# A change to a kernel

A Trainium2 kernel in raw Bass. Each change is traced through the code before it is run; then its result is given, and at the end why.

## The kernel

This version passes the check below. Parts that the changes do not touch are left out, as marked.

~~~python
from contextlib import ExitStack
import concourse.bass as bass
from concourse import mybir
P = 128
F32 = mybir.dt.float32
F32R = mybir.dt.float32r
BF16 = mybir.dt.bfloat16
F16 = mybir.dt.float16
I32 = mybir.dt.int32
U32 = mybir.dt.uint32
U8 = mybir.dt.uint8
ALU = mybir.AluOpType
ACT = mybir.ActivationFunctionType
AX = mybir.AxisListType
B, S, D = 4, 512, 512
QT = S // P
T = B * QT
KC = D // P
TOK = B * S
# ... lines 20 to 22 left out
class State:
# ... lines 24 to 37 left out
    def sems(self, *names):
        return [self.sem(n) for n in names]
def tensors(nc, stack):
    def sb(name, shape, dt):
        return stack.enter_context(nc.sbuf_tensor(name, shape, dt))
    def ps(name, shape, dt=F32):
        return stack.enter_context(nc.psum_tensor(name, shape, dt))
    return sb, ps
def reached(eng, sem, count):
    if not (isinstance(count, int) and count <= 0):
        eng.wait_ge(sem, count)
def setup(st, x_in):
    st.x_in = x_in
def layer0_attention(st, *args):
    st.l0_args = args
class Preparation:
    def __init__(self, st, loads, jobs, fills):
        self.st, self.loads, self.jobs, self.fills, self.banks = st, loads, jobs, fills, []
# ... lines 56 to 60 left out
        for dst, src in self.loads:
# ... lines 62 to 65 left out
    def turn(self, pe, j):
        sources, hi, lo = self.jobs[j]
# ... lines 68 to 78 left out
    def view(self, j):
        sources, hi, lo = self.jobs[j]
# ... lines 81 to 87 left out
    def take_hi(self, act, j):
        v, hi, lo = self.view(j)
# ... lines 90 to 93 left out
    def take_lo(self, dve, j):
        v, hi, lo = self.view(j)
        if j == 0 and self.fills:
            dve.wait_ge(self.filled, len(self.fills))
        dve.wait_ge(self.hi_done, j + 1)
        dve.tensor_tensor(lo, v, hi.bitcast(F32), ALU.subtract).then_inc(self.lo_done, 1)
# ... lines 100 to 120 left out
def norm_to_features(st, name, loads=(), jobs=(), fills=()):
    nc = st.nc
    R = 4
# ... lines 124 to 126 left out
    with ExitStack() as stack:
        sb, ps = tensors(nc, stack)
# ... lines 129 to 182 left out
def project(st, name, wT_hi, wT_lo, bias, kinds, q_dram, k_dram, v, vh):
# ... lines 184 to 194 left out
    with ExitStack() as stack:
        sb, ps = tensors(nc, stack)
        hi = [sb(f"{name}_hi{s}", [P, S], F32R) for s in range(2)]
        lo = [sb(f"{name}_lo{s}", [P, S], F32R) for s in range(2)]
# ... lines 199 to 201 left out
        with nc.Block() as block:
# ... lines 203 to 230 left out
            def _(act):
                act.sem_inc(vT_ready, 2)
                with act.Fori(0, B) as b:
                    for f in range(NT):
                        act.wait_ge(projected, b * NT + f + 1)
                        if f >= NQK:
                            n = f - NQK
                            act.wait_ge(v_turned, b * NV + n + 3 - V_LAG)
                            act.activation(vT[n % 2][:], bank[f % 2][:], ACT.Identity,
                                           bias=bias[:, f:f + 1]).then_inc(vT_ready, 1)
                        else:
                            act.wait_ge(stored[f % 2], 32 * (b * in_slot[f % 2] + f // 2) + 32)
                            act.activation(hi[f % 2][:], bank[f % 2][:], ACT.Identity,
                                           bias=bias[:, f:f + 1]).then_inc(hi_done, 1)
# ... lines 245 to 276 left out
class PairAttention:
    R = 6
    def __init__(self, st, stack, name, q_dram, k_dram, v, per_head, out):
        self.st, self.q_dram, self.k_dram, self.v, self.per_head, self.out = st, q_dram, k_dram, v, per_head, out
        self.NP = B * NH // 2
        self.STK, self.W, self.KN = 3 * HD, 2 * HD, 2 if per_head else 1
        self.add = out is st.x
        self.maxed, self.max_read, self.ms_ready, self.mrow_turned, self.mrow_ready, self.scored, self.exp_done = \
# ... lines 285 to 290 left out
        sb, ps = tensors(st.nc, stack)
# ... lines 292 to 306 left out
    def rounds(self, eng, body):
        R, NP = self.R, self.NP
# ... lines 309 to 317 left out
    def late(self, p, n):
# ... lines 319 to 325 left out
        for dst, part, src in ((self.qs[s], 0, q_src[0]), (self.ks[s], 2, k_src[0])):
# ... lines 327 to 349 left out
    def max_rows(self, pe, p, s):
        pe.wait_ge(self.ms_ready, p + 1)
# ... lines 352 to 374 left out
    def turn(self, pe, p):
        pe.wait_ge(self.oT_ready, p + 1)
        pe.wait_ge(self.mrow_ready, 2 * self.NP if self.late(p, 2) else 2 * (p + 3))
# ... lines 378 to 382 left out
    def tensor(self, pe):
        R = self.R
# ... lines 385 to 438 left out
    def take_oT(self, act, p):
        act.wait_ge(self.weighed, p + 1)
        reached(act, self.turned, p)
        act.activation(self.oT[:], self.o_bank[:], ACT.Copy).then_inc(self.oT_ready, 1)
# ... lines 443 to 461 left out
    def split_max(self, dve, p, s):
# ... lines 463 to 468 left out
        dve.tensor_scalar(m[:, :, :, 0:1], top, -1.0, None, ALU.mult).then_inc(self.max_hi_done, 1)
        dve.wait_ge(self.max_hi_done, p + 1)
        dve.scalar_tensor_tensor(m[:, :, :, 1:2], top, -1.0, m[:, :, :, 0:1].bitcast(F32), ALU.mult,
                                 ALU.subtract).then_inc(self.ms_ready, 1)
# ... lines 473 to 475 left out
    def normalise(self, dve, p):
        dve.wait_ge(self.turned, p + 1)
        dve.reciprocal(self.rden[:], self.o4[:, :, :, HD:HD + 1]).then_inc(self.rden_done, 1)
# ... lines 479 to 481 left out
        dve.tensor_tensor(self.on[:] if self.add else self.dest(p), self.o4[:, :, :, 0:HD],
                          self.rden[:].to_broadcast([P, QT, 2, HD]), ALU.mult).then_inc(self.o_read, 1)
# ... lines 484 to 535 left out
    sb, _ = tensors(st.nc, st.ctx)
    st.x = sb("x_res", [P, T, D], F32)
    st.ident = sb("ident", [P, P], F32)
    st.ident_r = sb("ident_r", [P, P], F32R)
def features(st, stack, name):
    st.xT_hi = sb_tensor(st.nc, stack, f"{name}_xT_hi", [P, KC, TOK], F32R)
    st.xT_lo = sb_tensor(st.nc, stack, f"{name}_xT_lo", [P, KC, TOK], F32R)
def column(v):
    return v.rearrange("(p a) -> p a", a=1)
class Ring:
    def __init__(self, st, name, banks, jobs):
        self.st, self.banks, self.jobs = st, banks, jobs
        self.turned, self.hi_done, self.lo_done = st.sems(f"{name}_turned", f"{name}_hi_done", f"{name}_lo_done")
    def turn(self, pe, j):
        sources, hi, lo = self.jobs[j]
# ... lines 551 to 558 left out
    def view(self, j):
        sources, hi, lo = self.jobs[j]
        v = self.banks[j % len(self.banks)][0:sources[0].shape[1], 0:sum(s.shape[0] for s in sources)]
        return v if len(hi.shape) == 2 else v.rearrange("p (a b) -> p a b", a=hi.shape[1])
    def take_hi(self, act, j):
        act.wait_ge(self.turned, j + 1)
        act.activation(self.jobs[j][1], self.view(j), ACT.Copy).then_inc(self.hi_done, 1)
    def take_lo(self, dve, j):
        sources, hi, lo = self.jobs[j]
        dve.wait_ge(self.hi_done, j + 1)
        dve.tensor_tensor(lo, self.view(j), hi.bitcast(F32), ALU.subtract).then_inc(self.lo_done, 1)
class Norm:
    def __init__(self, st, stack, name, xn):
        sb, _ = tensors(st.nc, stack)
        self.st, self.xn, self.links, self.groups = st, xn, 0, {}
        self.bn = sb(f"{name}_bn", [P, T, 6], F32)
        self.mv = sb(f"{name}_mv", [P, 7, T], F32)
        self.chain, self.var_ready, self.std_ready, self.xn_ready = st.sems(
# ... lines 577 to 595 left out
    def root(self, act, g, tiles):
        act.wait_ge(self.var_ready, g + 1)
        act.activation(self.mv[:, 2, tiles], self.mv[:, 1, tiles], ACT.Sqrt).then_inc(self.std_ready, 1)
# ... lines 599 to 603 left out
    def normalise(self, dve, t):
        dve.tensor_scalar(self.xn[t % len(self.xn)], self.st.x[:, t, :], self.mv[:, 3, t:t + 1], self.mv[:, 4, t:t + 1],
                          ALU.mult, ALU.add).then_inc(self.xn_ready, 1)
def batch_tiles(b):
    return slice(b * QT, (b + 1) * QT)
def project_and_attend(st, Wq_w, Wq_b, Wk_w, Wk_b, Wv_w, Wv_b):
    nc, x_in = st.nc, st.x_in
    NF = KC + 1
# ... lines 612 to 614 left out
    st.carried = ExitStack()
    with ExitStack() as under:
        wT_hi, wT_lo = (sb_tensor(nc, under, f"l0_wT_{part}", [P, KC, NW], F32R) for part in ("hi", "lo"))
    later = sb_tensor(nc, st.carried, "fa_raw", [P, 2 * KC * NW])
    st.fa_raw = (later[:, 0:T * C].rearrange("p (t c) -> p t c", t=T),
                 later[:, T * C:T * C + 2 * C].rearrange("p (n c) -> p n c", n=2))
    ctx_in, fa_Wq, fa_Wk = st.fa_inputs
    with ExitStack() as stack:
        sb, _ = tensors(nc, stack)
        v = sb("l0_v", [P, T, 1, HD], F32)
        features(st, stack, "l0")
        bias = sb("l0_bias", [P, NF], F32)
# ... lines 627 to 649 left out
        x_loaded = st.sems(*(f"x_loaded_{b}" for b in range(B)))
        w_loaded, zeroed, made, ident_r_made = st.sems("w_loaded", "ident_zeroed", "ident_made", "ident_r_made")
        projected, kv_ready, klo_done, hi_done, lo_done, v_turned, v_read = st.sems(
            "projected", "kv_ready", "klo_done", "hi_done", "lo_done", "v_turned", "v_read")
        k_stored, fa_loaded = st.sems("k_stored", "fa_loaded")
        q_stored = st.sems(*(f"q_stored_{f}" for f in range(KC)))
        with nc.Block() as block:
# ... lines 657 to 697 left out
            def _(pool):
                pool.memset(st.ident[:], 0.0).then_inc(zeroed, 1)
# ... lines 700 to 772 left out
            def _(act):
                def take(b, f):
# ... lines 775 to 785 left out
                    act.activation(k_hi[:], src[0:HD, :], ACT.Identity, bias=bias[0:HD, KC:NF]).then_inc(kv_ready, 1)
# ... lines 787 to 801 left out
            def _(dve):
# ... lines 803 to 828 left out
                dve.tensor_copy(st.ident_r[:], st.ident[:]).then_inc(ident_r_made, 1)
# ... lines 830 to 858 left out
        sb, _ = tensors(st.nc, stack)
# ... lines 860 to 866 left out
    st.fa_inputs = ctx_in, Wq, Wk
    st.stage(project_and_attend, *st.l0_args)
    mix_by_context(st, bq, bk)
def mix_by_context(st, bq, bk):
    nc = st.nc
    assert S == D
    with ExitStack() as stack:
        sb, ps = tensors(nc, stack)
# ... lines 875 to 879 left out
        bias = sb("fa_bias", [P, 2], F32)
# ... lines 881 to 884 left out
        hi = [sb(f"fa_hi{n}", [P, S], F32R) for n in range(2)]
        lo = [sb(f"fa_lo{n}", [P, S], F32R) for n in range(2)]
# ... lines 887 to 894 left out
        turn = [ps(f"fa_turn{n}", [P, 512]) for n in range(3)]
        b_loaded, worked, work_read, hi_done, scored, nmax_ready, exp_done, rden_done, prob_ready = st.sems(
# ... lines 897 to 924 left out
        with nc.Block() as block:
            @block.sync
            def _(sp):
                for n, vec in enumerate((bq, bk)):
                    sp.dma_start(bias[:, n:n + 1], column(vec), allow_slow_non_contiguous=True).then_inc(b_loaded, 16)
                sp.wait_ge(b_loaded, 32)
            @block.tensor
            def _(pe):
# ... lines 933 to 980 left out
                for b in range(B):
                    more = b + 1 < B
# ... lines 983 to 1003 left out
            def _(act):
                def take_qk(b, n):
# ... lines 1006 to 1008 left out
                    act.activation(hi[n][:], work[n][:], ACT.Identity, bias=bias[:, n:n + 1]).then_inc(hi_done, 1)
                def exponentials(b):
                    for q in range(QT):
                        act.wait_ge(nmax_ready, QT * b + q + 1)
                        act.activation(prob[b % 2][:, q, :], energy[(QT * b + q) % 3][:], ACT.Exp,
                                       bias=nmax[:, q:q + 1], accum_out=den[:, q:q + 1]).then_inc(exp_done, 1)
                def normalise(b):
                    act.wait_ge(rden_done, b + 1)
                    for q in range(QT):
                        act.activation(prob[b % 2][:, q, :], prob[b % 2][:, q, :], ACT.Identity,
                                       scale=rden[:, q:q + 1]).then_inc(prob_ready, 1)
# ... lines 1020 to 1031 left out
                for b in range(B):
                    more = b + 1 < B
# ... lines 1034 to 1050 left out
            def _(dve):
# ... lines 1052 to 1061 left out
                def invert(b):
                    dve.wait_ge(exp_done, QT * (b + 1))
                    reached(dve, prob_ready, QT * b)
                    dve.reciprocal(rden[:], den[:]).then_inc(rden_done, 1)
# ... lines 1066 to 1079 left out
                for c in range(CC):
                    ring.take_lo(dve, at["w", c])
# ... lines 1082 to 1088 left out
                for b in range(B):
                    more = b + 1 < B
                    for q in range(3):
                        ring.take_lo(dve, at["x", b, q])
                    if more:
                        take_qk(b + 1, 0)
                    ring.take_lo(dve, at["x", b, 3])
                    ring.take_lo(dve, at["a", b, 0])
                    if more:
                        take_qk(b + 1, 1)
                    for k in range(1, QT):
                        ring.take_lo(dve, at["a", b, k])
                    if more:
# ... lines 1102 to 1115 left out
def turn_scales(nc, st, scale, gate_up_scales, down_scales, weights):
    NC = scale.shape[2]
    with ExitStack() as stack:
        sb, ps = tensors(nc, stack)
        s16 = sb("ffn_s16", [KC, 2 * NC * P], F16)
        d16 = sb("ffn_d16", [NC, D], F16)
        s32 = sb("ffn_s32", [KC, 2 * NC * P], F32)
        d32 = sb("ffn_d32", [NC, D], F32)
        norm_to_features(st, "ffn", [(s16[:], gate_up_scales), (d16[:], down_scales)] + weights)
        gu_bank, dn_bank = ps("ffn_gu_scales", [P, 512]), ps("ffn_dn_scales", [P, 512])
        s32_ready, s_turned = st.sems("s32_ready", "s_turned")
        with nc.Block() as block:
            @block.tensor
            def _(pe):
                pe.wait_ge(s32_ready, 2)
                for f in range(2 * NC):
                    pe.matmul(gu_bank[:, f * KC:(f + 1) * KC], s32[:, f * P:(f + 1) * P], st.ident[0:KC, 0:KC],
                              start=True, stop=True)
                for o in range(KC):
                    last = pe.matmul(dn_bank[:, o * NC:(o + 1) * NC], d32[:, o * P:(o + 1) * P], st.ident[0:NC, 0:NC],
                                     start=True, stop=True)
                last.then_inc(s_turned, 1)
            @block.vector
            def _(dve):
                dve.tensor_copy(s32[:], s16[:]).then_inc(s32_ready, 1)
                dve.tensor_copy(d32[:], d16[:]).then_inc(s32_ready, 1)
                dve.wait_ge(s_turned, 1)
                gu = gu_bank[:, 0:2 * NC * KC].rearrange("p (n c k) -> p c n k", n=2, k=KC)
# ... lines 1144 to 1150 stand in the diff
    NC = I // P
    WORDS = D // 8
    MAG, SIGN, BASE = 7 << 22, 1 << 31, 124 << 23
    with ExitStack() as stack:
        sb, ps = tensors(nc, stack)
        features(st, stack, "ffn")
        packed = sb("ffn_packed", [P, 2 * NC, WORDS], I32)
        dpacked = sb("ffn_dpacked", [P, KC, I // 8], I32)
        scale = sb("ffn_scale", [P, 2, NC, 3, KC], F32)
        csc = sb("ffn_csc", [P, 2, 3 * KC], F32)
        turn_scales(nc, st, scale, gate_up_scales, down_scales,
                    [(packed[:], gate_up_packed.rearrange("(f p) w -> p f w", p=P)),
                     (dpacked[:], down_packed.rearrange("(o p) w -> p o w", p=P))])
        mag = sb("ffn_mag", [P, 3, D], I32)
        sgn = sb("ffn_sgn", [P, 3, D], I32)
# ... lines 1166 to 1189 stand in the diff
                    body(2 * j + s, s)
            for c in range(NC // 2 * 2, NC):
                body(c, c % 2)
# ... lines 1193 to 1204 stand in the diff
                    last.then_inc(turned, 1)
                def gate_up(c, s, b, n, m0, m1):
                    bank = (g_bank, u_bank)[n][b % 2]
                    if m0 == 0:
                        pe.wait_ge(h_ready if n else silu_done, B * c + b + 1)
                    passes = [(w[s][:, n, k, :], x[:, k, b * S:(b + 1) * S]) for k in range(KC)
                              for w, x in ((gu_hi, st.xT_hi), (gu_hi, st.xT_lo), (gu_lo, st.xT_hi))]
                    for m in range(m0, m1):
                        last = pe.matmul(bank[:], *passes[m], start=(m == 0), stop=(m == 3 * KC - 1))
                    if m1 == 3 * KC:
                        last.then_inc(gu_done, 1)
                def down(c, s, b, t):
# ... lines 1217 to 1250 stand in the diff
                    turn_weights(0, n)
                chunk(0, 0)
                with pe.Fori(0, (NC - 2) // 2) as j:
                    chunk(2 * j + 1, 1)
# ... lines 1255 to 1278 stand in the diff
                    act.wait_ge(gu_done, 2 * u + 1)
                    act.wait_ge(h_ready, u + 1)
                    act.activation(sl[b % 2][:], g_bank[b % 2][:], ACT.Silu).then_inc(silu_done, 1)
                def take_h(c, b):
                    u = B * c + b
                    act.wait_ge(h_ready, u + 3)
                    act.activation(h_hi[b % 2][:], h32[b % 2][:], ACT.Copy).then_inc(h_hi_done, 1)
# ... lines 1286 to 1316 stand in the diff
                dve.sem_inc(h_ready, 2)
                dve.sem_inc(y_read, 2)
                def unpack(c, part):
                    dst, keep, at = ((mag, MAG, 22), (sgn, SIGN - (1 << 32), 28))[part]
                    for j in range(8):
                        shift = at - 4 * j
                        op = ALU.logical_shift_left if shift >= 0 else ALU.logical_shift_right
                        gu_words = packed[:].rearrange("p (n c) w -> p c n w", n=2)[:, bass.ds(c, 1), :, :]\
                            .rearrange("p a n w -> p (a n) w")
                        dn_words = dpacked[:, :, bass.ds(c * (P // 8), P // 8)]
                        dve.tensor_scalar(dst[:, 0:2, :].rearrange("p n (w e) -> p n w e", e=8)[:, :, :, j],
                                          gu_words, abs(shift), keep, op, ALU.bitwise_and)
                        last = dve.tensor_scalar(
                            dst[:, 2, :].rearrange("p (o w e) -> p o w e", o=KC, e=8)[:, :, :, j],
                            dn_words, abs(shift), keep, op, ALU.bitwise_and)
                    return last
                def magnitudes(c):
                    reached(dve, f_ready, c)
                    unpack(c, 0).then_inc(mag_in, 1)
                def exponents(c):
                    dve.wait_ge(mag_in, c + 1)
# ... lines 1338 to 1345 stand in the diff
                    reached(dve, turned, 3 * c)
                    dve.scalar_tensor_tensor(w32[:], g, 0.25, g, ALU.min, ALU.add).then_inc(f_ready, 1)
                def signs(c):
                    reached(dve, w_ready, c)
                    unpack(c, 1).then_inc(sgn_ready, 1)
                def put_signs(c):
                    dve.wait_ge(scaled, c + 1)
                    dve.wait_ge(sgn_ready, c + 1)
                    wi = w32[:].bitcast(I32)
# ... lines 1355 to 1362 stand in the diff
                    if part == 0:
                        dve.wait_ge(silu_done, u + 3)
                        dve.wait_ge(gu_done, 2 * u + 2)
                        dve.tensor_tensor(h32[b % 2][:], u_bank[b % 2][:], sl[b % 2][:], ALU.mult).then_inc(h_ready, 1)
                    else:
# ... lines 1368 to 1389 stand in the diff
                        add_before(1)
                        if b == 3 and more:
                            take_lo(c + 1, 1 - s, 1)
                        add_before(2)
                        hidden(c, b, 0)
                        add_before(3)
                        hidden(c, b, 1)
                        if b == 0 and more:
                            values(c + 1)
                            signs(c + 1)
                        if b == 1 and more:
                            put_signs(c + 1)
                        if b >= 2 and not (known and c >= NC - 2):
                            (magnitudes, exponents)[b - 2](c + 2)
                magnitudes(0)
                exponents(0)
                values(0)
                signs(0)
                put_signs(0)
                for n in range(2):
# ... lines 1410 to 1432 stand in the diff
    return last
def layer1_attention(st, Wqkv_w, Wqkv_b, out_w, out_b):
    nc = st.nc
    kinds = ["q"] * KC + ["k"] * KC + ["v"] * KC
    q_dram = nc.dram_tensor("l1_q", (2, D, TOK), F32).ap()
    k_dram = nc.dram_tensor("l1_k", (2, D, TOK), F32).ap()
    with ExitStack() as outer:
        sb, _ = tensors(nc, outer)
# ... lines 1441 to 1444 left out
        with ExitStack() as stack:
# ... lines 1446 to 1449 left out
            bias = sb("l1_bias", [P, 3 * KC], F32)
            raw = v[:].rearrange("p t h d -> p (t h d)").rearrange("p (f d) -> p f d", d=D)
            sources = [Wqkv_w[n * D:(n + 1) * D, :] for n in range(3)] + [out_w]
            loads = [(raw[:, n * KC:(n + 1) * KC, :], w.rearrange("(f p) d -> p f d", p=P))
                     for n, w in enumerate(sources)]
            loads.append((bias[:], Wqkv_b.rearrange("(f p) -> p f", p=P)))
            loads.append((out_bias[:], out_b.rearrange("(a d) -> a d", a=1).to_broadcast([P, D])))
            parts = [[w[:, :, n * D:(n + 1) * D] for w in (wT_hi, wT_lo)] for n in range(3)] + [(ow_hi, ow_lo)]
            jobs = [([raw[:, n * KC + f, c * P:(c + 1) * P] for f in range(KC)], hi[:, c, :], lo[:, c, :])
                    for n, (hi, lo) in enumerate(parts) for c in range(KC)]
            norm_to_features(st, "l1a", loads, jobs)
            project(st, "l1p", wT_hi, wT_lo, bias, kinds, q_dram, k_dram, v, P // HD)
# ... lines 1462 to 1464 left out
def sb_tensor(nc, stack, name, shape, dt=F32):
    return stack.enter_context(nc.sbuf_tensor(name, shape, dt))
def output_projection(st, ao, w_hi, w_lo, bias):
    nc = st.nc
    with ExitStack() as stack:
        sb, ps = tensors(nc, stack)
# ... lines 1471 to 1473 left out
        turn = [ps(f"op_turn{s}", [P, D]) for s in range(2)]
        bank = [ps(f"op_bank{s}", [P, D]) for s in range(2)]
        copied, turned, hi_done, lo_done, done, read, biased = st.sems(
            "op_copied", "op_turned", "op_hi", "op_lo", "op_done", "op_read", "op_biased")
        with nc.Block() as block:
            @block.gpsimd
            def _(pool):
                with pool.Fori(0, T) as t:
                    xt = st.x[:, bass.ds(t, 1), :].rearrange("p a d -> p (a d)")
                    pool.tensor_tensor(xt, xt, bias[:], ALU.add).then_inc(biased, 1)
            @block.tensor
            def _(pe):
                def turn_a(t, s):
                    pe.wait_ge(copied, t + 1)
                    pe.wait_ge(lo_done, t + 1)
                    turn_tile(pe, turn[s], a32[s], st.ident[:]).then_inc(turned, 1)
                def product(t, s):
# ... lines 1491 to 1493 left out
                    for c in range(KC):
                        for a, w in ((a_hi, w_hi), (a_hi, w_lo), (a_lo, w_hi)):
# ... lines 1496 to 1508 left out
            def _(act):
                act.sem_inc(done, 2)
                with act.Fori(0, T // 2) as j:
                    for s in range(2):
# ... lines 1513 to 1515 left out
                        act.activation(a_hi[s][:], turn[s][:], ACT.Copy).then_inc(hi_done, 1)
            @block.vector
            def _(dve):
# ... lines 1519 to 1524 left out
                def take_lo(t, s):
                    dve.wait_ge(hi_done, t + 1)
                    dve.tensor_tensor(a_lo[s][:], turn[s][:], a_hi[s][:].bitcast(F32), ALU.subtract)\
                        .then_inc(lo_done, 1)
# ... lines 1529 to 1545 left out
def routed_mixture(st, Wr, U, V, attr, Wa, out):
    nc = st.nc
    NS, R = Wr.shape[0], U.shape[2]
# ... lines 1549 to 1551 left out
    with ExitStack() as stack:
        sb, ps = tensors(nc, stack)
# ... lines 1554 to 1563 left out
        with ExitStack() as loading:
# ... lines 1565 to 1573 left out
            for r in range(0, R, 4):
                hi, lo = (w[:].rearrange("p c (s r) -> p r s c", r=R)[:, r:r + 4] for w in (u_hi, u_lo))
# ... lines 1576 to 1596 left out
        g_bank = [ps(f"mix_g_bank{n}", [P, S]) for n in range(2)]
# ... lines 1598 to 1600 left out
        v_hi_done, made, scored, sc_read, sc_turned, sc_taken, chain, e_in, e_out, aw_in, aw_out, g_ready, g_turned, \
            gT_hi_done, gT_done = st.sems(
                "v_hi_done", "made", "scored", "sc_read", "sc_turned", "sc_taken", "mix_chain", "e_in", "e_out",
                "aw_in", "aw_out", "g_ready", "g_turned", "gT_hi_done", "gT_done")
        hu_done, hu_copied, spread_done, z_made, z_hi_done, z_lo_done, out_done, x_ready, stored = st.sems(
            "hu_done", "hu_copied", "spread_done", "z_made", "z_hi_done", "z_lo_done", "out_done", "x_ready",
            "stored")
        with nc.Block() as block:
# ... lines 1609 to 1695 left out
            def _(act):
                act.sem_inc(hu_copied, 2)
                for c in range(FC):
                    act.activation(v_hi[:, c, :], v32[:, c, :], ACT.Copy).then_inc(v_hi_done, 1)
                for b in range(B):
# ... lines 1701 to 1703 left out
                    act.activation(scT[:], sc_bank[0:NS, :], ACT.Copy).then_inc(sc_read, 1)
                act.wait_ge(aw_in, 1)
                act.activation(aw[:, 1, :], aw[:, 0, :], ACT.Exp, scale=-1.0).then_inc(aw_out, 1)
                act.wait_ge(e_in, 1)
                act.activation(e[:], e[:], ACT.Exp).then_inc(e_out, 1)
                for b in range(B):
                    act.wait_ge(g_turned, b + 1)
                    act.wait_ge(made, 6)
                    act.activation(gT_hi[0:NS, b * S:(b + 1) * S], turn_bank[0:NS, :], ACT.Copy).then_inc(gT_hi_done, 1)
                def copy_hidden(i, c):
                    act.wait_ge(hu_done, i + 1)
                    act.wait_ge(z_made, i + 1)
                    act.activation(hu[c % 2], hu_bank[c % 2][:], ACT.Copy).then_inc(hu_copied, 1)
                def two_batches(start):
                    for n in range(2 * FC):
                        i, s, c = start + n, n // FC, n % FC
                        act.wait_ge(z_made, i + 3)
                        act.activation(z_hi[s][:, c, :], z[c % 2], ACT.Copy).then_inc(z_hi_done, 1)
# ... lines 1722 to 1729 left out
            def _(dve):
# ... lines 1731 to 1779 left out
                dve.tensor_tensor(g[:], g[:], over(den, 3, full), ALU.mult).then_inc(g_ready, 1)
# ... lines 1781 to 1785 left out
                def batch(b, s, first):
                    for c in range(FC):
# ... lines 1788 to 1790 left out
                        dve.tensor_tensor(z[c % 2], g_bank[c % 2][:], hu[c % 2], ALU.mult).then_inc(z_made, 1)
# ... lines 1792 to 1816 left out
def cross_attention(st, ctx_in, mask, Wq, Wk, Wv, Wo):
    nc = st.nc
    HX = 128
# ... lines 1820 to 1823 left out
    scale = HX ** -0.5
    with ExitStack() as stack:
        sb, ps = tensors(nc, stack)
# ... lines 1827 to 1858 left out
        mask_in, mask_ready, maximum_next, rounding_next, raw_in_0, raw_in_1, split, weighed_first = st.sems(
            "mask_in", "mask_ready", "maximum_next", "rounding_next", "raw_in_0", "raw_in_1", "split", "weighed_first")
        k_done, k_hi_done, k_lo_done, vT_done, vT_copied, v_done, v_hi_done, v_lo_done, q_done, q_hi_done, \
            q_lo_done = st.sems("k_done", "k_hi_done", "k_lo_done", "vT_done", "vT_copied", "v_done", "v_hi_done",
                                "v_lo_done", "q_done", "q_hi_done", "q_lo_done")
        scored, maxed, exp_done, clamped, inverted, turned, pT_hi_done, pT_lo_done, weighed, o_hi_done, o_lo_done, \
            out_done, added = st.sems("scored", "maxed", "exp_done", "clamped", "inverted", "turned", "pT_hi_done",
# ... lines 1866 to 1883 left out
        with nc.Block() as block:
            @block.sync
            def _(sp):
                def load(g):
                    for i, n in enumerate(STAGING):
# ... lines 1889 to 1900 left out
                        else:
                            sp.dma_start(raw[n][:], Wo[bass.ds((g * NR + i - 3) * HX, HX), :]).then_inc(raw_in[n], 16)
# ... lines 1903 to 2080 left out
            def _(act):
                def take_k(u, s):
                    act.wait_ge(k_done, u + 1)
                    reached(act, scored, NR * QT * (u - 1))
                    act.activation(k_hi[s][:], bank_a[:], ACT.Copy).then_inc(k_hi_done, 1)
                def take_vT(u):
                    act.wait_ge(vT_done, u + 1)
                    reached(act, v_done, u)
                    act.activation(vT[:], bank_b[:], ACT.Copy).then_inc(vT_copied, 1)
                def take_v(u, s):
                    act.wait_ge(v_done, u + 1)
                    reached(act, weighed, NR * (u - 1))
                    act.activation(v_hi[s][:], bank_b[:], ACT.Copy).then_inc(v_hi_done, 1)
                def take_q(u, r):
# ... lines 2095 to 2097 left out
                    act.activation(q_hi[r][:], bank_a[:], ACT.Copy).then_inc(q_hi_done, 1)
                def take_pT(u, r, kt):
# ... lines 2100 to 2104 left out
                    act.activation(pT_hi[:, kt % (QT - 1), :], t_bank[kt % 2][:], ACT.Copy).then_inc(pT_hi_done, 1)
                def take_o(n):
                    act.wait_ge(weighed, n + 1)
                    reached(act, out_done, QT * n)
                    act.activation(o_hi[:], o_bank[:], ACT.Copy).then_inc(o_hi_done, 1)
                def exponential(u, r, q):
# ... lines 2111 to 2113 left out
                    act.activation(prob[:, q, :], prob[:, q, :], ACT.Exp, bias=nmax[:, q:q + 1], scale=-1.0,
                                   accum_out=den[:, r, 0, q:q + 1]).then_inc(exp_done, 1)
# ... lines 2116 to 2151 left out
            def _(dve):
                def take_lo(hi_done, count, lo, bank, hi, lo_done):
                    dve.wait_ge(hi_done, count)
                    dve.tensor_tensor(lo, bank, hi.bitcast(F32), ALU.subtract).then_inc(lo_done, 1)
# ... lines 2156 to 2169 left out
                def bias_of(u):
                    reached(dve, maxed, NR * QT * u)
                    dve.tensor_scalar(mask_bias[:], mask8[:, bass.ds(u % B, 1), :].rearrange("p a s -> p (a s)"),
                                      -LOW, LOW, ALU.mult, ALU.add).then_inc(mask_ready, 1)
# ... lines 2174 to 2222 left out
                def invert_sum(n, r):
# ... lines 2224 to 2226 left out
                    dve.reciprocal(den[:, r, 2, :], den[:, r, 1, :]).then_inc(inverted, 1)
# ... lines 2228 to 2247 left out
        st = State(nc, ctx)
# ... lines 2249 to 2273 left out
~~~

## The check

Each version is built for the chip and then run in the instruction-level simulator with its race detector on. The run must end, and the outputs must be finite and agree with the reference within bounds. A version can fail by a data race, a semaphore race, a deadlock, NaN or inf, wrong values, a read of memory that it has not written, or a refusal by the build. The simulator fills memory that was never written with NaN and refuses most reads of bytes that still belong to an earlier tile.

## Change 1, to the kernel above

~~~diff
--- before.py
+++ after.py
@@ -1144,7 +1144,7 @@
                 dn = dn_bank[:, 0:KC * NC].rearrange("p (o c) -> p c o", o=KC)
                 for row, by in enumerate((4.0, -1.0)):
                     dve.tensor_scalar(scale[:, row, :, 0:2, :], gu, by, None, ALU.mult)
-                    dve.tensor_scalar(scale[:, row, :, 2, :], dn, by, None, ALU.mult)
+                dve.tensor_copy(scale[:, 0, :, 2, :], dn)
 def packed_ffn(st, gate_up_packed, gate_up_scales, down_packed, down_scales):
     nc = st.nc
     I = gate_up_packed.shape[0] // 2
@@ -1166,24 +1166,30 @@
         w32 = sb("ffn_w32", [P, 3, D], F32)
         gu_hi = [sb(f"ffn_gu_hi{s}", [P, 2, KC, P], F32R) for s in range(2)]
         gu_lo = [sb(f"ffn_gu_lo{s}", [P, 2, KC, P], F32R) for s in range(2)]
-        dn_hi = [sb(f"ffn_dn_hi{s}", [P, D], F32R) for s in range(2)]
-        dn_lo = [sb(f"ffn_dn_lo{s}", [P, D], F32R) for s in range(2)]
+        dn = [sb(f"ffn_dn{s}", [P, D], F32R) for s in range(2)]
+        ysc = [sb(f"ffn_ysc{s}", [P, KC], F32) for s in range(2)]
         sl = [sb(f"ffn_sl{s}", [P, S], F32) for s in range(2)]
         h32 = [sb(f"ffn_h32{s}", [P, S], F32) for s in range(2)]
         h_hi = [sb(f"ffn_h_hi{s}", [P, S], F32R) for s in range(2)]
         h_lo = [sb(f"ffn_h_lo{s}", [P, S], F32R) for s in range(2)]
-        y = sb("ffn_y", [P, T, D], F32)
+        yT = sb("ffn_yT", [P, KC, TOK], F32)
         ss = sb("ffn_ss", [P, 4, T], F32)
         turn = [ps(f"ffn_turn{s}", [P, 512]) for s in range(2)]
         g_bank = [ps(f"ffn_g{s}", [P, S]) for s in range(2)]
         u_bank = [ps(f"ffn_u{s}", [P, S]) for s in range(2)]
-        y_bank = [ps(f"ffn_y{s}", [P, D]) for s in range(2)]
+        y_bank = [ps(f"ffn_y{s}", [P, S]) for s in range(2)]
         mag_in, mag_ready, sgn_ready, csc_ready, f_ready, scaled, w_ready, turned, w_hi, turn_read = st.sems(
             "mag_in", "mag_ready", "sgn_ready", "csc_ready", "f_ready", "scaled", "w_ready", "turned",
             "w_hi", "turn_read")
+        ysc_ready, y_turned, y_kept = st.sems("ysc_ready", "y_turned", "y_kept")
         gu_done, silu_done, h_ready, h_hi_done, h_lo_done, y_done, y_read, y_zero, sq_done, ms_ready, rms_ready = \
             st.sems("gu_done", "silu_done", "h_ready", "h_hi_done", "h_lo_done", "y_done", "y_read", "y_zero",
                     "sq_done", "ms_ready", "rms_ready")
+        kept = [x[:].bitcast(F32)[:, n, :] for x in (mag, sgn) for n in range(3)] + [w32[:, n, :] for n in range(3)]
+        late = [turn[0], turn[1], g_bank[0], u_bank[0], g_bank[1], u_bank[1], y_bank[0], y_bank[1]]
+        KEPT = T - len(late)
+        def turned_y(t):
+            return turn[t % 2] if t < KEPT else late[t - KEPT]
         def chunks(eng, body):
             with eng.Fori(0, NC // 2) as j:
                 for s in range(2):
@@ -1193,12 +1199,17 @@
         with nc.Block() as block:
             @block.gpsimd
             def _(pool):
-                pool.memset(y[:], 0.0).then_inc(y_zero, 1)
+                pool.memset(csc[:, 0, 2 * KC:], 4.0).then_inc(y_zero, 1)
+                pool.memset(csc[:, 1, 2 * KC:], -1.0).then_inc(y_zero, 1)
+                pool.memset(yT[:], 0.0).then_inc(y_zero, 1)
             @block.tensor
             def _(pe):
                 def turn_weights(c, n):
                     pe.wait_ge(w_ready, c + 1)
-                    pe.wait_ge(turn_read, 3 * c + n + (1 if n else 2))
+                    if n == 0:
+                        reached(pe, w_hi, 3 * c)
+                    else:
+                        pe.wait_ge(turn_read, 2 * c + (2 if n == 1 else 3))
                     for k in range(KC):
                         last = pe.transpose(turn_of(c, n)[:, k * P:(k + 1) * P], w32[:, n, k * P:(k + 1) * P],
                                             st.ident[:])
@@ -1217,34 +1228,53 @@
                     u = B * c + b
                     if t == 0:
                         pe.wait_ge(h_lo_done, u + 1)
-                        pe.wait_ge(turn_read, 3 * c + 5)
-                    pe.wait_ge(y_read, QT * u + t + 1)
-                    for m, (h, w) in enumerate(((h_hi, dn_hi), (h_hi, dn_lo), (h_lo, dn_hi))):
-                        last = pe.matmul(y_bank[t % 2][:], h[b % 2][:, t * P:(t + 1) * P], w[s][:],
-                                         start=(m == 0), stop=(m == 2))
+                        pe.wait_ge(w_hi, 3 * c + 3)
+                    pe.wait_ge(y_read, KC * u + t + 1)
+                    for m, h in enumerate((h_hi, h_lo)):
+                        last = pe.matmul(y_bank[t % 2][:], dn[s][:, t * P:(t + 1) * P], h[b % 2][:],
+                                         start=(m == 0), stop=(m == 1))
                     last.then_inc(y_done, 1)
                 def turn_of(c, n):
                     return turn[n % 2]
+                def turn_y(t):
+                    b = t // QT
+                    if t % QT == 0:
+                        pe.wait_ge(y_read, KC * (B * (NC - 1) + b + 1) + 2)
+                        if t == 0:
+                            pe.wait_ge(w_hi, 3 * NC)
+                    if 2 <= t < KEPT + 2:
+                        pe.wait_ge(y_kept, t - 1)
+                    for k in range(KC):
+                        last = pe.transpose(turned_y(t)[:, k * P:(k + 1) * P], yT[:, k, t * P:(t + 1) * P],
+                                            st.ident[:])
+                    last.then_inc(y_turned, 1)
                 def chunk(c, s):
                     known = isinstance(c, int)
                     more = not (known and c == NC - 1)
-                    pe.wait_ge(turn_read, 3 * c + 4)
+                    pe.wait_ge(turn_read, 2 * c + 4)
                     for b in range(B):
                         def down_before(t):
                             if b:
                                 down(c, s, b - 1, t)
                             elif not (known and c == 0):
                                 down(c - 1, 1 - s, B - 1, t)
+                        def finished(t):
+                            if b >= 2 and not more:
+                                turn_y(QT * (b - 2) + t)
                         gate_up(c, s, b, 0, 0, 8)
                         down_before(0)
+                        finished(0)
                         gate_up(c, s, b, 0, 8, 12)
                         down_before(1)
+                        finished(1)
                         if b == 3 and more:
                             turn_weights(c + 1, 1)
                         gate_up(c, s, b, 1, 0, 6)
                         down_before(2)
+                        finished(2)
                         gate_up(c, s, b, 1, 6, 12)
                         down_before(3)
+                        finished(3)
                         if b >= 2 and more:
                             turn_weights(c + 1, (b - 2) * 2)
                 for n in range(3):
@@ -1255,24 +1285,29 @@
                     chunk(2 * j + 2, 0)
                 for c in range((NC - 2) // 2 * 2 + 1, NC):
                     chunk(c, c % 2)
-                for t in range(QT):
+                for t in range(KC):
                     down(NC - 1, (NC - 1) % 2, B - 1, t)
+                    if t % 2:
+                        turn_y(KEPT + t - 1)
+                        turn_y(KEPT + t)
+                for t in range(KEPT + QT, T):
+                    turn_y(t)
             @block.scalar
             def _(act):
                 act.sem_inc(silu_done, 2)
                 def scale_weights(c):
                     act.wait_ge(csc_ready, c + 1)
                     act.wait_ge(f_ready, c + 1)
-                    for n in range(3):
+                    for n in range(2):
                         for k in range(KC):
                             col = n * KC + k
-                            last = act.activation(w32[:, n, k * P:(k + 1) * P], w32[:, n, k * P:(k + 1) * P],
-                                                  ACT.Identity, bias=csc[:, 1, col:col + 1],
-                                                  scale=csc[:, 0, col:col + 1])
-                    last.then_inc(scaled, 1)
+                            act.activation(w32[:, n, k * P:(k + 1) * P], w32[:, n, k * P:(k + 1) * P],
+                                           ACT.Identity, bias=csc[:, 1, col:col + 1], scale=csc[:, 0, col:col + 1])
+                    act.activation(w32[:, 2, :], w32[:, 2, :], ACT.Identity, bias=csc[:, 1, 2 * KC:2 * KC + 1],
+                                   scale=csc[:, 0, 2 * KC:2 * KC + 1]).then_inc(scaled, 1)
                 def take_hi(c, s, n):
                     act.wait_ge(turned, 3 * c + n + 1)
-                    dst = dn_hi[s][:] if n == 2 else gu_hi[s][:, n, :, :].rearrange("p k f -> p (k f)")
+                    dst = dn[s][:] if n == 2 else gu_hi[s][:, n, :, :].rearrange("p k f -> p (k f)")
                     act.activation(dst, turn[n % 2][:], ACT.Copy).then_inc(w_hi, 1)
                 def silu(c, b):
                     u = B * c + b
@@ -1286,31 +1321,43 @@
                 def chunk(c, s):
                     more = not (isinstance(c, int) and c == NC - 1)
                     for b in range(B):
+                        ended = b >= 2 and not more
+                        if ended:
+                            keep(QT * (b - 2))
                         silu(c, b)
                         if b == 3 and more:
                             take_hi(c + 1, 1 - s, 1)
+                        if ended:
+                            keep(QT * (b - 2) + 1)
+                            keep(QT * (b - 2) + 2)
                         take_h(c, b)
                         if b == 0 and more:
                             scale_weights(c + 1)
                         if b >= 2 and more:
                             take_hi(c + 1, 1 - s, (b - 2) * 2)
-                        elif b >= 2:
-                            squares(b - 2)
-                def squares(b):
-                    act.wait_ge(y_read, QT * (B * (NC - 1) + b + 1) + 2)
-                    for t in range(b * QT, (b + 1) * QT):
-                        if t >= 2:
-                            act.wait_ge(sq_done, t - 1)
-                        act.activation(w32[:, t % 2, :], y[:, t, :], ACT.Square, accum_out=ss[:, 0, t:t + 1])\
-                            .then_inc(sq_done, 1)
+                        elif ended:
+                            keep(QT * (b - 2) + 3)
+                def square(t, source):
+                    act.activation(yT[:, :, t * P:(t + 1) * P], source.rearrange("p (k c) -> p k c", k=KC), ACT.Square,
+                                   accum_out=ss[:, 0, t:t + 1]).then_inc(sq_done, 1)
+                def keep(t):
+                    act.wait_ge(y_turned, t + 1)
+                    act.activation(kept[t], turned_y(t)[:], ACT.Copy).then_inc(y_kept, 1)
+                    act.wait_ge(y_kept, t + 1)
+                    square(t, kept[t])
+                act.wait_ge(y_zero, 3)
                 scale_weights(0)
                 for n in range(3):
                     take_hi(0, 0, n)
                 chunks(act, chunk)
-                squares(B - 2)
-                squares(B - 1)
-                act.wait_ge(ms_ready, 1)
-                act.activation(ss[:, 2, :], ss[:, 1, :], ACT.Sqrt).then_inc(rms_ready, 1)
+                for t in range(KEPT, T):
+                    act.wait_ge(y_turned, t + 1)
+                    square(t, turned_y(t)[:])
+                    if t == KEPT + QT - 1:
+                        act.wait_ge(ms_ready, 1)
+                        act.activation(ss[:, 2, 0:KEPT], ss[:, 1, 0:KEPT], ACT.Sqrt).then_inc(rms_ready, 1)
+                act.wait_ge(ms_ready, 3)
+                act.activation(ss[:, 2, KEPT:], ss[:, 1, KEPT:], ACT.Sqrt).then_inc(rms_ready, 1)
             @block.vector
             def _(dve):
                 dve.sem_inc(turn_read, 2)
@@ -1338,8 +1385,8 @@
                     dve.tensor_scalar(mag[:], mag[:], BASE, None, ALU.bitwise_or).then_inc(mag_ready, 1)
                 def values(c):
                     reached(dve, scaled, c)
-                    dve.tensor_copy(csc[:].rearrange("p r (n k) -> p r n k", n=3),
-                                    scale[:, :, bass.ds(c, 1), :, :].rearrange("p r a n k -> p r (a n) k"))\
+                    dve.tensor_copy(csc[:, :, 0:2 * KC].rearrange("p r (n k) -> p r n k", n=2),
+                                    scale[:, :, bass.ds(c, 1), 0:2, :].rearrange("p r a n k -> p r (a n) k"))\
                         .then_inc(csc_ready, 1)
                     g = mag[:].bitcast(F32)
                     dve.wait_ge(mag_ready, c + 1)
@@ -1355,8 +1402,7 @@
                     dve.tensor_tensor(wi, wi, sgn[:], ALU.bitwise_xor).then_inc(w_ready, 1)
                 def take_lo(c, s, n):
                     dve.wait_ge(w_hi, 3 * c + n + 1)
-                    hi, lo = (dn_hi[s][:], dn_lo[s][:]) if n == 2 else \
-                        (x[s][:, n, :, :].rearrange("p k f -> p (k f)") for x in (gu_hi, gu_lo))
+                    hi, lo = (x[s][:, n, :, :].rearrange("p k f -> p (k f)") for x in (gu_hi, gu_lo))
                     dve.tensor_tensor(lo, turn[n % 2][:], hi.bitcast(F32), ALU.subtract).then_inc(turn_read, 1)
                 def hidden(c, b, part):
                     u = B * c + b
@@ -1368,22 +1414,30 @@
                         dve.wait_ge(h_hi_done, u + 1)
                         dve.tensor_tensor(h_lo[b % 2][:], h32[b % 2][:], h_hi[b % 2][:].bitcast(F32), ALU.subtract)\
                             .then_inc(h_lo_done, 1)
-                def add_y(c, b, t):
-                    v = QT * (B * c + b) + t
+                def y_scales(c, s):
+                    if not (isinstance(c, int) and c == 0):
+                        dve.wait_ge(y_read, KC * B * (c - 1) + 2)
+                    dve.tensor_copy(ysc[s][:].rearrange("p (a k) -> p a k", a=1), scale[:, 0, bass.ds(c, 1), 2, :])\
+                        .then_inc(ysc_ready, 1)
+                def add_y(c, s, b, t):
+                    v = KC * (B * c + b) + t
+                    if b == 0 and t == 0:
+                        dve.wait_ge(ysc_ready, c + 1)
                     dve.wait_ge(y_done, v + 1)
-                    yt = y[:, b * QT + t, :]
-                    dve.tensor_tensor(yt, y_bank[t % 2][:], yt, ALU.add).then_inc(y_read, 1)
+                    yt = yT[:, t, b * S:(b + 1) * S]
+                    dve.scalar_tensor_tensor(yt, y_bank[t % 2][:], ysc[s][:, t:t + 1], yt, ALU.mult, ALU.add)\
+                        .then_inc(y_read, 1)
                 def chunk(c, s):
                     known = isinstance(c, int)
                     more = not (known and c == NC - 1)
                     for b in range(B):
                         def add_before(t):
                             if b:
-                                add_y(c, b - 1, t)
+                                add_y(c, s, b - 1, t)
                             elif not (known and c == 0):
-                                add_y(c - 1, B - 1, t)
+                                add_y(c - 1, 1 - s, B - 1, t)
                         if b == 0:
-                            take_lo(c, s, 2)
+                            y_scales(c, s)
                         if b == 3 and more:
                             take_lo(c + 1, 1 - s, 0)
                         add_before(0)
@@ -1410,23 +1464,36 @@
                     take_lo(0, 0, n)
                 magnitudes(1)
                 exponents(1)
-                dve.wait_ge(y_zero, 1)
+                dve.wait_ge(y_zero, 3)
                 chunk(0, 0)
                 with dve.Fori(0, (NC - 2) // 2) as j:
                     chunk(2 * j + 1, 1)
                     chunk(2 * j + 2, 0)
                 for c in range((NC - 2) // 2 * 2 + 1, NC):
                     chunk(c, c % 2)
-                for t in range(QT):
-                    add_y(NC - 1, B - 1, t)
-                dve.wait_ge(sq_done, T)
-                dve.tensor_scalar(ss[:, 1, :], ss[:, 0, :], 1.0 / D, 1e-6, ALU.mult, ALU.add).then_inc(ms_ready, 1)
-                dve.wait_ge(rms_ready, 1)
-                dve.reciprocal(ss[:, 3, :], ss[:, 2, :]).then_inc(ms_ready, 1)
-                dve.wait_ge(ms_ready, 2)
-                for t in range(T):
-                    dve.scalar_tensor_tensor(st.x[:, t, :], y[:, t, :], ss[:, 3, t:t + 1], st.x[:, t, :], ALU.mult,
-                                             ALU.add)
+                def mean_squares(a, z):
+                    dve.wait_ge(sq_done, z)
+                    dve.tensor_scalar(ss[:, 1, a:z], ss[:, 0, a:z], 1.0 / D, 1e-6, ALU.mult, ALU.add)\
+                        .then_inc(ms_ready, 1)
+                def inverses(n, a, z):
+                    dve.wait_ge(rms_ready, n + 1)
+                    dve.reciprocal(ss[:, 3, a:z], ss[:, 2, a:z]).then_inc(ms_ready, 1)
+                    dve.wait_ge(ms_ready, 2 * n + 2)
+                def add_x(t, source):
+                    dve.scalar_tensor_tensor(st.x[:, t, :], source, ss[:, 3, t:t + 1], st.x[:, t, :], ALU.mult, ALU.add)
+                last = (NC - 1) % 2
+                add_y(NC - 1, last, B - 1, 0)
+                add_y(NC - 1, last, B - 1, 1)
+                mean_squares(0, KEPT)
+                add_y(NC - 1, last, B - 1, 2)
+                add_y(NC - 1, last, B - 1, 3)
+                inverses(0, 0, KEPT)
+                for t in range(KEPT):
+                    add_x(t, kept[t])
+                mean_squares(KEPT, T)
+                inverses(1, KEPT, T)
+                for t in range(KEPT, T):
+                    add_x(t, turned_y(t)[:])
 def turn_tile(eng_pe, bank, source, ident):
     for c in range(KC):
         last = eng_pe.transpose(bank[:, c * P:(c + 1) * P], source[:, c * P:(c + 1) * P], ident)
~~~

### Trace

1. Hunks in order.
- `turn_scales`: row 0 of `scale[..2..]` becomes a plain copy of `dn`; row 1 of it is no longer written.
- Tensors: `dn_hi`/`dn_lo` become `dn[2]`; `ysc[2]` `[P,4]` is new; `y` becomes `yT` `[P,4,2048]`; semaphores `ysc_ready`, `y_turned`, `y_kept`; lists `kept` and `late`.
- Pool: three memsets, on `csc` columns 8..11 and on `yT`.
- PE: new waits in `turn_weights`, `down` and `chunk`; `down` swaps its operands; `turn_y` is added.
- ACT: `scale_weights`, `take_hi`, `keep`, `square`, a split Sqrt.
- DVE: `values`, `take_lo`, `y_scales`, `add_y`, a split ending.

2. Is every byte of `scale` that is read still written? `values` now reads `scale[:, :, ds(c,1), 0:2, :]`, both rows written by the gate/up `tensor_scalar`. `y_scales` reads `scale[:, 0, c, 2, :]`, written by the new copy. Nobody printed reads row 1 of index 2. The merge `(a n)` has a of size 1 with stride 12 against n stride 4, size 2. Is that a legal merge? The unchanged `gu_words` merges a size-1 a of stride WORDS with n of stride NC*WORDS, so a size-1 dim merges freely.

3. Does the arithmetic hold? g is min(g, .25)+g, giving .25, .375, .5, .625, .75, 1, 1.25, 1.75. Times 4 minus 1 gives 0, .5, 1, 1.5, 2, 3, 4, 6. These are short mantissas, exact in `dn` as F32R, so dropping the low part loses nothing. The turned bank holds partition e (hidden), column k*P+p (feature). Stationary `dn[:, t*P:..]` and moving `h` `[P,512]` give features t*P+p by tokens, one full bank. `ysc[s][:, t:t+1]` is the scale of feature t*P+p for chunk c, from `dn_bank` column o*NC+c. The factor is applied per chunk before summing, as block scales need.

4. csc constants: `memset(csc[:, 0, 2*KC:], 4.0)` and -1.0 write columns 8..11. ACT waits `y_zero` 3 before `scale_weights(0)`, and only all three memsets reach 3. DVE's `values(0)` may run beside the memsets, but writes columns 0..7. Disjoint bytes.

5. `turn_weights` waits. `turn_read` starts at 2 and gains two per chunk.
- c=0: n=0 no wait, n=1 needs 2, n=2 needs 3, which is `take_lo(0,0,0)`.
- c=1: n=0 needs `w_hi` 3, the dn read of turn[0]; n=1 needs 4, the lo of (0,1); n=2 needs 5, the lo of (1,0).
- Chunk start needs 2c+4, both lo parts of c.

The n=2 bank is read by ACT only, so `w_hi` suffices. `down` waits `w_hi` 3c+3, the write of `dn[s]`. Overwriting `dn[1-s]` waits `turned` 3(c+1)+3, which follows `down(c-1,..,3)` on PE; the Trainium skill (TensorE) states matmuls complete in program order.

6. `add_y` and `ysc`. With v = 4u+t, PE waits `y_read` v+1, meaning add v-2 is finished: same bank free. `y_scales(c)` overwrites the slot of c-2, whose last add leaves `y_read` at 16(c-1)-1+1+2 = 16(c-1)+2, the awaited number. c=1 awaits 2, the initial increment. The reader waits `ysc_ready` c+1 at b=0,t=0, and chunk c-1's last batch uses slot `1-s`. The in-place `yt` is read a whole chunk later, ordered through `y_done` and the PE wait on `y_read`. Operands are one PSUM tensor, one SBUF tensor and an SBUF scalar, which is legal.

7. Parity. ACT uses `chunks`, whose loop covers 2*(NC//2) dynamic values, and `more` turns false only for an int c. With even NC, ACT would await weights of chunk NC even in the passing version, so NC is odd. Then c=NC-1 is an int on all three engines, and the endings match.

8. The last chunk, b=2. Could the new chain cycle?
- PE: g passes 0..8 (needs silu of b=0), down(1,0), turn_y(0), which needs every b=0 add: 4(4(NC-1)+1)+2, issued by DVE in its b=1.
- ACT: keep(0) needs `y_turned` 1, available.
- PE: g passes 8..12, down(1,1), turn_y(1), u passes, down(1,2), turn_y(2) with `y_kept` 1.
- ACT: silu(2), keep(1), keep(2), take_h(2), keep(3).
- PE: turn_y(3) needs `y_kept` 2, from keep(1), which needs only silu(2) before it.

take_h(2) needs DVE's hidden(2,0), fed by silu and `gu_done`; both arrive. For b=3, keep(4) needs turn_y(4), behind down(2,0), which needs `h_lo_done` of b=2, after take_h(2). turn_y(5), (6), (7) need `y_kept` 4, 5, 6, each already reachable. No cycle.

9. Are the `kept` buffers free? mag's last reader is `values(NC-1)`, seen by ACT through `f_ready` NC. sgn's is `put_signs(NC-1)`, seen through `w_ready`, PE and `turned`. w32[:,0..1] were read by transposes covered by `turned` 3NC. `magnitudes(c+2)` stops at c=NC-3. The list has 9 slots for KEPT=8.

10. Late banks. turn_y(8), (9) need `y_kept` 7, 8, the copies of tiles 6 and 7. Tiles 10..13 take g0, u0, g1, u1 with no wait of their own. Could hidden or silu of b=3 still read these? They follow down(3,0), which waited `h_lo_done` of b=3; that lies after `h_ready`, after silu of b=3. Earlier increments are counted in. Tiles 14, 15 use y0, y1: turn_y(12) waited 4(4(NC-1)+4)+2, every add. turn_y(0) had `w_hi` 3NC and `turn_read` 2(NC-1)+4 for the turn banks.

11. Square overwrites `yT` columns of tile t only after `y_turned` t+1, and all adds to that batch preceded the transpose. `keep` waits `y_kept` t+1 before reading its own copy. The source view `[P,4,128]` matches the destination. `yT` keeps tokens in order, so tile t lands as `st.x[:, t, :]`.

12. Ending. DVE: add(3,0), add(3,1), `sq_done` 8, then `ms_ready` 1, adds 2 and 3, then `rms_ready` 1. ACT gives that after square(11), needing turn_y(11), behind down(3,3), which needs only add(3,1). turn_y(12) needs add(3,3), issued before `inverses(0)`. `ms_ready` goes 1, 2, 3, 4; ACT awaits 1 and 3; DVE awaits 2 and 4. `rms_ready` is 1, 2. DVE reads the late banks only after `sq_done` 16, so ACT has left them and PE is finished: no bank collision. Scalars from reciprocal are guarded by the `ms_ready` wait.

13. Space: four 2 KiB buffers become two plus 32 bytes, and y/yT are equal, so it shrinks; PSUM count is unchanged. Three more semaphores; the code of `State.sem` is left out, so the total stays unproved.

14. Forecast: no fault found. The riskiest new access is transposing `yT` into `g_bank`/`u_bank` without a dedicated wait; `pe.wait_ge(h_lo_done, u + 1)` in `down` for the last batch closes it. A pass is expected.

Verdict before the run: it passes the check (chance of passing: 88 in 100).

### Result

The version passed the check. It also gave the right result on a Trainium2 chip.

## Why change 1 passed

A near version deadlocked:

~~~text
DeadlockException: Deadlock detected!
simulate(): machine quiescent with 13 timeline(s) still parked — deadlock:
  The program has branches, so an instruction said to be still to come may never run.
  Core 0: ACT is stuck at I-5912 (EventSemaphore, just before kernel.py:1304): y_zero_104 (Sem134) is 1 and must be >= 3. Everything found on this core that adds to it has run; PL I-4778 (Memset, kernel.py:1204) is the last in program order.
  Core 0: PE is stuck at I-4782 (Matmult, kernel.py:1214): w_ready_90 (Sem120) is 0 and must be >= 1. DVE I-6209 (TensorTensor, kernel.py:1402) would add 1, but comes 1 instruction after I-6208, where DVE is stuck; 4 more instructions would add to it.
[cut]
~~~

From that version to this one:

~~~diff
--- before.py
+++ after.py
@@ -1200,6 +1200,6 @@
             @block.gpsimd
             def _(pool):
-                pool.memset(csc[:, 0, 2 * KC:], 4.0)
-                pool.memset(csc[:, 1, 2 * KC:], -1.0)
+                pool.memset(csc[:, 0, 2 * KC:], 4.0).then_inc(y_zero, 1)
+                pool.memset(csc[:, 1, 2 * KC:], -1.0).then_inc(y_zero, 1)
                 pool.memset(yT[:], 0.0).then_inc(y_zero, 1)
             @block.tensor
~~~

The easiest place to break it is the start. The constants in `csc` columns 8 to 11 now come from Pool, and ACT reads column 8 through `scale=csc[:, 0, 2 * KC:2 * KC + 1]` and its bias twin. `act.wait_ge(y_zero, 3)` stands before `scale_weights(0)`, and DVE has `dve.wait_ge(y_zero, 3)` before `chunk(0, 0)`. All three memsets carry `.then_inc(y_zero, 1)`, so 3 is reachable and is reached only when both constants and the zeroed `yT` have been written.

In the near version only the `yT` memset incremented. Its message says `y_zero` "is 1 and must be >= 3" and that everything found that adds to it has run. ACT therefore never starts `scale_weights(0)`, and `scaled` stays 0. DVE is stuck one instruction before the `w_ready` increment, likely at `dve.wait_ge(scaled, c + 1)`, and PE sees `w_ready` at 0. The rule comes from the code and the message: a wait needs increments that add up to the number it names.

The ending also holds. Tiles 10 to 13 enter the g and u banks after `pe.wait_ge(h_lo_done, u + 1)` for the last batch. Tiles 14 and 15 enter the y banks after `turn_y(12)` has waited for `y_read` 16·NC+2, every add.

The trace in hindsight. Step 4 decided it: it counted three increments against the wait for 3, the very place where the near version hangs.

Step 10 is false in "Tiles 10..13 take g0, u0, g1, u1 with no wait of their own": tile 12 has `t % QT == 0` and waits for `y_read` 16·NC+2, as the same step says later. Only 10, 11 and 13 lack one. The order claimed still holds.

Step 3's "exact in `dn` as F32R" rests on the width of F32R; the check and the chip run bear out the result. Step 7's odd NC is inferred from the loops, since I is not printed. Step 13's semaphore total rests on left-out lines, and the build that passed settles it.

To carry over. When a change moves constants or zero fills to another engine and raises the awaited count, count the increments actually attached to those instructions, and confirm that the count covers every fill the waiting engines use.
